# A change to a kernel

A Trainium2 kernel in Tile. Each change is traced through the code before it is run; then its result is given, and at the end why.

## The inputs

From the reference program:

~~~python
kernel_name = 'mk_seq_preln_d2_jaxref_r8_b31a83'
~~~

The reference program's inputs, by name, type and shape:

~~~text
L0_attn_x: float32 [16, 256, 128]
L0_attn_Wqkv: float32 [128, 384]
L0_attn_bqkv: float32 [384]
L0_attn_Wout: float32 [128, 128]
L0_attn_bout: float32 [128]
L0_ffn_wf: float32 [128, 128]
L0_ffn_uf: float32 [128, 128]
L0_ffn_bf: float32 [128]
L0_ffn_wi: float32 [128, 128]
L0_ffn_ui: float32 [128, 128]
L0_ffn_bi: float32 [128]
L0_ffn_wc: float32 [128, 128]
L0_ffn_uc: float32 [128, 128]
L0_ffn_bc: float32 [128]
L0_ffn_wo: float32 [128, 128]
L0_ffn_uo: float32 [128, 128]
L0_ffn_bo: float32 [128]
L0_ffn_in_c: float32 [128]
L1_attn_w_qkv: float32 [384, 128]
L1_attn_w_out: float32 [128, 128]
L1_ffn_Wr: float32 [128, 16]
L1_ffn_br: float32 [16]
L1_ffn_W1: float32 [16, 128, 256]
L1_ffn_b1: float32 [16, 256]
L1_ffn_W2: float32 [16, 256, 128]
L1_ffn_b2: float32 [16, 128]
~~~

## The kernel

This version passes the check below. Parts that the changes do not touch are left out, as marked.

~~~python
import math
from contextlib import ExitStack
import concourse.bass as bass
import concourse.tile as tile
from concourse import mybir
from concourse.masks import make_identity
from concourse._compat import with_exitstack
F32 = mybir.dt.float32
AF = mybir.ActivationFunctionType
ALU = mybir.AluOpType
AX = mybir.AxisListType
PSUM = bass.MemoryType.PSUM
B, S, D = 16, 256, 128
HEADS, HD = 16, 8
NG, GH, ROW = 4, 4, 32
GAP = ROW // HD
P = 128
# ... lines 18 to 25 stand in the diff
def kernel_body(ctx: ExitStack, tc: tile.TileContext, a: dict, out: bass.AP):
    nc = tc.nc
    const = ctx.enter_context(tc.tile_pool(name="const", bufs=1))
    keep = ctx.enter_context(tc.tile_pool(name="keep", bufs=1))
    def load(name, shape, src=None, eng=None):
        t = const.tile(shape, F32, tag=name, name=name)
        (eng or nc.scalar).dma_start(out=t, in_=a[name] if src is None else src)
        return t
    x_in = a["x"].rearrange("b (c p) d -> p b c d", p=P)
    out_v = out.rearrange("b (c p) d -> p b c d", p=P)
    xpool = ctx.enter_context(tc.tile_pool(name="x_in", bufs=4))
    def load_x(b):
        t = xpool.tile([P, NC_, D], F32, tag="x0", name="x0")
        nc.sync.dma_start(out=t, in_=x_in[:, b])
        return t
    AHEAD = 3
    loaded = [load_x(b) for b in range(AHEAD)]
    wq = load("wq", [P, D])
    wk = load("wk", [P, D])
    bq = load("bq", [P, 1])
    bk = load("bk", [P, 1])
    wv = load("wv", [P, D])
    bv = load("bv", [P, 1])
    wo1 = load("wo1", [P, D])
    bo1 = load("bo1", [P, D], a["bo1"].partition_broadcast(P))
    wg = load("wg", [P, 3, D], eng=nc.sync)
    ug = load("ug", [P, 3, D], eng=nc.sync)
    bg = load("bg", [P, 3], eng=nc.sync)
    in_c = load("in_c", [P, 1], eng=nc.sync)
    woT = load("woT", [P, D], eng=nc.sync)
    uoT = load("uoT", [P, D], eng=nc.sync)
    bo = load("bo", [P, D], a["bo"].partition_broadcast(P), eng=nc.sync)
    wq2 = load("wq2", [P, 2, D], eng=nc.sync)
    wkv2 = load("wkv2", [P, 2 * D], eng=nc.sync)
    wo2 = load("wo2", [P, D], eng=nc.sync)
    cosT = load("cosT", [P, S], eng=nc.sync)
    sinT = load("sinT", [P, S], eng=nc.sync)
    cosN = load("cosN", [P, NC_, HD], a["cosN"].rearrange("(c p) d -> p c d", p=P), eng=nc.sync)
    sinN = load("sinN", [P, NC_, HD], a["sinN"].rearrange("(c p) d -> p c d", p=P), eng=nc.sync)
    bmask = load("bmask", [P, D + HEADS], eng=nc.sync)
    desc = load("desc", [P, E], a["desc"].partition_broadcast(P), eng=nc.sync)
# ... lines 67 to 80 stand in the diff
    nc.gpsimd.memset(mhalf, -0.5)
    uh = const.tile([P, 3, D], F32, tag="uh", name="uh")
    nc.vector.tensor_scalar_mul(uh, ug, 0.5)
    uoh = const.tile([P, D], F32, tag="uoh", name="uoh")
    nc.vector.tensor_scalar_mul(uoh, uoT, 0.5)
    bgh = const.tile([P, 3], F32, tag="bgh", name="bgh")
    nc.vector.tensor_scalar_mul(bgh[:, 0:2], bg[:, 0:2], 0.5)
# ... lines 88 to 94 stand in the diff
        ve = small.tile([P, NC_], F32, tag="ln_ve", name="ln_ve")
        rs = small.tile([P, NC_], F32, tag="ln_rs", name="ln_rs")
        for c in range(NC_):
            nc.vector.bn_stats(st[:, c, :], src[:, c, :])
            nc.vector.bn_aggr(mv[:, c, :], st[:, c, :])
        nc.gpsimd.tensor_scalar_add(ve, mv[:, :, 1], EPS)
        nc.gpsimd.tensor_tensor(rs, ve, mhalf, ALU.pow)
        return mv, rs
    def ln_apply(work, src, mv, rs, tag):
        y = work.tile([P, NC_, D], F32, tag=tag, name=tag)
        for c in range(NC_):
            nc.vector.tensor_scalar(
                y[:, c, :], src[:, c, :], mv[:, c, 0:1], rs[:, c : c + 1], ALU.subtract, ALU.mult
            )
        return y
    def layernorm(small, work, src, tag):
        return ln_apply(work, src, *ln_stats(small, src), tag)
    def transposed(ps_pool, src, dst):
        ps = ps_pool.tile([P, 512], F32, tag="misc", name="ps_tr")
# ... lines 114 to 119 stand in the diff
        work = st.enter_context(tc.tile_pool(name="work", bufs=2))
        ppool = st.enter_context(tc.tile_pool(name="probs", bufs=4))
        cpool = st.enter_context(tc.tile_pool(name="carry", bufs=2))
        ps_me = st.enter_context(tc.tile_pool(name="ps_me", bufs=3, space=PSUM))
        ps_x = st.enter_context(tc.tile_pool(name="ps_x", bufs=2, space=PSUM))
        zeros = heads.tile([GH, NG, S], F32, tag="zeros", name="zeros")
        nc.gpsimd.memset(zeros, 0.0)
        ones = heads.tile([GH, NG, S], F32, tag="ones", name="ones")
        nc.gpsimd.memset(ones, 1.0)
        def every(t, step, first):
            return t.rearrange("(p f) g s -> f p g s", f=step)[first]
        qas_all, kas_all = [], []
        for i in range(3):
            for lst, nm in ((qas_all, "qa"), (kas_all, "ka")):
                t = heads.tile([P, NG, S], F32, tag=f"{nm}{i}", name=f"{nm}{i}")
                nc.vector.memset(t, 0.0)
                lst.append(t)
            nc.sync.dma_start(out=every(kas_all[i], ROW, 1), in_=ones)
        vas = []
        for i in range(3):
            t = heads.tile([P, NC_, HEADS, ROW], F32, tag=f"va{i}", name=f"va{i}")
            nc.gpsimd.memset(t, 0.0)
            nc.gpsimd.memset(t[:, :, :, HD : HD + 1], 1.0)
            vas.append(t)
        pb1 = ps_x.tile([P, D], F32, tag="misc", name="pb1")
        nc.tensor.matmul(pb1, lhsT=bv.to_broadcast([P, P]), rhs=wo1, start=True, stop=True)
        bo1v = heads.tile([P, D], F32, tag="bo1v", name="bo1v")
        nc.vector.tensor_tensor(bo1v, pb1, bo1, ALU.add)
        bqs = heads.tile([P, 1], F32, tag="bqs", name="bqs")
        nc.vector.tensor_scalar_mul(bqs, bq, SCALE)
        now = {}
        def stats(b):
            x0 = loaded[b]
            if b + AHEAD < B:
                loaded.append(load_x(b + AHEAD))
            now["ln1", b] = x0, *ln_stats(small, x0)
            xb = now["xb", b] = work.tile([P, NC_, D], F32, tag="xb", name="xb", bufs=5)
            nc.gpsimd.tensor_tensor(
                xb, x0, bo1v.unsqueeze(1).to_broadcast([P, NC_, D]), ALU.add
            )
        def normal(b):
            now["y1", b] = ln_apply(work, *now.pop(("ln1", b)), "ln1")
        def flip(b):
            yT = now["yT", b] = work.tile([P, S], F32, tag="yT", name="yT")
            transposed(ps_x, now.pop(("y1", b)), yT)
        def queries_keys(b):
            yT = now["yT", b]
            qa, ka = qas_all[b % 3], kas_all[b % 3]
            pqk = ps_x.tile([P, 2, S], F32, tag="misc", name="pqk")
            nc.tensor.matmul(pqk[:, 0], lhsT=wq, rhs=yT, start=True, stop=True)
            nc.tensor.matmul(pqk[:, 1], lhsT=wk, rhs=yT, start=True, stop=True)
            qc = work.tile([P, S], F32, tag="qc", name="qc")
            nc.scalar.activation(qc, pqk[:, 0], AF.Identity, bias=bqs, scale=SCALE)
            kc = work.tile([P, S], F32, tag="kc", name="kc")
            nc.scalar.activation(kc, pqk[:, 1], AF.Identity, bias=bk)
            nc.sync.dma_start(out=every(qa, ROW, 1), in_=zeros)
            for g in range(NG):
                rows = slice(g * ROW, (g + 1) * ROW)
                nc.sync.dma_start(out=every(qa, GAP, 0)[:, g], in_=qc[rows])
                nc.sync.dma_start(out=every(ka, GAP, 0)[:, g], in_=kc[rows])
        def values(b):
            yT = now.pop(("yT", b))
            pv = ps_x.tile([P, NC_, HEADS, HD], F32, tag="misc", name="pv")
            for c in range(NC_):
                nc.tensor.matmul(
                    pv[:, c].rearrange("p h d -> p (h d)"),
                    lhsT=yT[:, c * P : (c + 1) * P], rhs=wv, start=True, stop=True,
                )
            nc.scalar.copy(vas[b % 3][:, :, :, 0:HD], pv)
        def scores(bm, im, be, ie):
            pm = psc = None
            if 0 <= bm < B:
                gm, jm = im // 2, 2 * (im % 2)
                qm, km = qas_all[bm % 3], kas_all[bm % 3]
                if im == 0:
                    now["nmax", bm] = small.tile([P, NC_, NG, GH], F32, tag="nmax", name="nmax")
                pm = ps_me.tile([P, 2, NC_, S], F32, tag="me", name="pm")
            if 0 <= be < B:
                ge, je = ie // 2, 2 * (ie % 2)
                qe, ke = qas_all[be % 3], kas_all[be % 3]
                psc = ps_me.tile([P, 2, NC_, S], F32, tag="me", name="psc")
# ... lines 201 to 215 left out
            if pm is not None:
                nc.vector.tensor_reduce(
                    now["nmax", bm][:, :, gm, jm : jm + 2].rearrange("p c j -> p j c"),
                    pm, AX.X, ALU.max, negate=True,
                )
            if psc is not None:
                pr = now["pr", be, ie] = ppool.tile([P, 2, NC_, S], F32, tag="pr", name="pr")
                nc.scalar.activation(pr, psc, AF.Exp)
        def place_maxima(b, half):
            g0 = 2 * half
            pt = ps_x.tile([P, S], F32, tag="misc", name="pt")
            for c in range(NC_):
                nc.tensor.transpose(
                    pt[: 2 * GH, c * P : (c + 1) * P],
                    now["nmax", b][:, c, g0 : g0 + 2, :].rearrange("p g j -> p (g j)"), ident,
                )
            nm = small.tile([2 * GH, S], F32, tag="nmT", name="nmT")
            nc.scalar.copy(nm, pt[: 2 * GH, :])
# ... lines 234 to 237 left out
        def weighted(b, g):
            prs = [now.pop(("pr", b, 2 * g + i)) for i in range(2)]
            av = ps_x.tile([P, S], F32, tag="misc", name="av")
# ... lines 241 to 247 left out
            if g == 0:
                now["oT", b] = work.tile([P, NG, S], F32, tag="oT", name="oT")
            nc.scalar.copy(now["oT", b][:, g], av)
        def divide(b):
            oT = now.pop(("oT", b))
            at = now["at", b] = work.tile([P, NC_, D], F32, tag="at", name="at")
            for c in range(NC_):
                po = ps_x.tile([P, HEADS, ROW], F32, tag="misc", name="po")
                for g in range(NG):
                    nc.tensor.transpose(
                        po[:, GH * g : GH * (g + 1), :].rearrange("p h r -> p (h r)"),
                        oT[:, g, c * P : (c + 1) * P], ident,
                    )
                rden = small.tile([P, HEADS], F32, tag="rden", name="rden")
                nc.vector.reciprocal(rden, po[:, :, HD])
                nc.vector.tensor_tensor(
                    at[:, c].rearrange("p (h d) -> p h d", d=HD), po[:, :, 0:HD],
                    rden.unsqueeze(2).to_broadcast([P, HEADS, HD]), ALU.mult,
                )
        def flip_heads(b):
            aT = now["aT", b] = work.tile([P, S], F32, tag="aT", name="aT")
            transposed(ps_x, now.pop(("at", b)), aT)
        def project(b):
            aT = now.pop(("aT", b))
            po = ps_x.tile([P, NC_, D], F32, tag="misc", name="po")
            for c in range(NC_):
                nc.tensor.matmul(
                    po[:, c], lhsT=aT[:, c * P : (c + 1) * P], rhs=wo1, start=True, stop=True
                )
            nc.vector.tensor_tensor(xr[:, b], po, now.pop(("xb", b)), ALU.add)
            now["ln2", b] = xr[:, b], *ln_stats(small, xr[:, b])
        def normal2(b):
            now["y2", b] = ln_apply(work, *now.pop(("ln2", b)), "ln2")
        def flip2(b):
            transposed(ps_x, now.pop(("y2", b)), xT2[:, b])
        c2 = cpool.tile([P, S], F32, tag="c2", name="c2")
        nc.vector.tensor_scalar_mul(c2, in_c.to_broadcast([P, S]), 2.0)
        now["c2", -1] = c2
        def gate(b, i):
            pg = ps_x.tile([P, S], F32, tag="misc", name="pg")
            nc.tensor.matmul(pg, lhsT=wg[:, i], rhs=xT2[:, b], start=True, stop=False)
            nc.tensor.matmul(pg, lhsT=uh[:, i], rhs=now["c2", b - 1], start=False, stop=True)
            t = now["gate", b, i] = work.tile([P, S], F32, tag=f"gate{i}", name=f"gate{i}")
            nc.scalar.activation(
                t, pg, AF.Tanh, bias=bgh[:, i : i + 1], scale=0.5 if i < 2 else 1.0
            )
        def forget(b):
            t = now["keep", b] = work.tile([P, S], F32, tag="keep_c", name="keep_c")
            nc.vector.scalar_tensor_tensor(
                t, now.pop(("gate", b, 0)), 1.0, now["c2", b - 1], ALU.add, ALU.mult
            )
        def update(b):
            add_c = work.tile([P, S], F32, tag="add_c", name="add_c")
            new = now["c2", b] = cpool.tile([P, S], F32, tag="c2", name="c2")
            nc.vector.scalar_tensor_tensor(
                add_c, now.pop(("gate", b, 1)), 1.0, now.pop(("gate", b, 2)), ALU.add, ALU.mult
            )
            nc.vector.scalar_tensor_tensor(
                new, now.pop(("keep", b)), 0.5, add_c, ALU.mult, ALU.add
            )
        UNITS = (
            ((weighted, -1, 3), (flip, 2), (forget, -2)),
            ((place_maxima, 0, 1), (divide, -1)),
            ((weighted, 0, 0), (flip_heads, -1), (stats, 3)),
            ((queries_keys, 2), (values, 2), (normal, 3)),
            ((weighted, 0, 1), (project, -1)),
            ((place_maxima, 1, 0), (gate, -2, 2), (normal2, -1)),
            ((weighted, 0, 2), (flip2, -1), (update, -2)),
            ((gate, -1, 0), (gate, -1, 1)),
        )
        with tc.manual_schedule():
            for n in range(-3, B + 2):
                for u, steps in enumerate(UNITS):
                    scores(n + 1, u, n, u ^ 1)
                    for step, off, *args in steps:
                        if 0 <= n + off < B:
                            step(n + off, *args)
                if 1 <= n <= 4:
                    load_experts(4 * (n - 1))
        c2 = now["c2", B - 1]
        pc = ps_x.tile([P, NC_, D], F32, tag="misc", name="pc")
        for c in range(NC_):
            nc.tensor.matmul(
                pc[:, c], lhsT=c2[:, c * P : (c + 1) * P], rhs=uoh, start=True, stop=True
            )
        cuo = heads.tile([P, NC_, D], F32, tag="cuo", name="cuo")
        nc.vector.tensor_tensor(cuo, pc, bo.unsqueeze(1).to_broadcast([P, NC_, D]), ALU.add)
        for b in range(0, B, 2):
            ph = ps_x.tile([P, 2, NC_, D], F32, tag="misc", name="ph")
            for i in range(2):
                for c in range(NC_):
                    nc.tensor.matmul(
                        ph[:, i, c], lhsT=xT2[:, b + i, c * P : (c + 1) * P], rhs=woT,
                        start=True, stop=True,
                    )
            z = work.tile([P, 2, NC_ * D], F32, tag="z", name="z")
            nc.vector.tensor_tensor(
                z, ph.rearrange("p i c d -> p i (c d)"),
                cuo.rearrange("p c d -> p (c d)").unsqueeze(1).to_broadcast([P, 2, NC_ * D]),
                ALU.add,
            )
            hh = work.tile([P, 2, NC_ * D], F32, tag="hh", name="hh")
            nc.scalar.activation(hh, z, AF.Tanh)
            nc.gpsimd.tensor_tensor(
                xr[:, b : b + 2].rearrange("p i c d -> p (i c d)"),
                xr[:, b : b + 2].rearrange("p i c d -> p (i c d)"),
                hh.rearrange("p i x -> p (i x)"), ALU.add,
# ... lines 355 to 366 stand in the diff
            e = work.tile([P, n], F32, tag=tag + "_e", name=tag + "_e")
            nc.scalar.activation(e, m, AF.Exp)
            f = work.tile([P, n], F32, tag=tag + "_f", name=tag + "_f")
            nc.vector.scalar_tensor_tensor(f, src, 0.0, e, ALU.max, ALU.add)
            return f
        def batch(b):
            y = layernorm(small, work, xr[:, b], "ln3")
            yield
            yT = work.tile([P, S], F32, tag="yT", name="yT")
            transposed(ps_x, y, yT)
            yield
            pq = ps_q.tile([P, 2, S], F32, tag="pq", name="pq")
            for i in range(2):
                nc.tensor.matmul(pq[:, i], lhsT=wq2[:, i], rhs=yT, start=True, stop=True)
            qc = work.tile([P, S], F32, tag="qc", name="qc")
            nc.vector.tensor_tensor(qc, pq[:, 0], cosT, ALU.mult)
            qs = work.tile([P, S], F32, tag="qs", name="qs")
            nc.vector.tensor_tensor(qs, pq[:, 1], sinT, ALU.mult)
            qr = work.tile([P, S], F32, tag="qr", name="qr")
            nc.gpsimd.tensor_tensor(qr, qc, qs, ALU.add)
            qf = elu1(qr, S, "qe")
            yield
            pkv = ps_k.tile([P, NC_, 2, D], F32, tag="pkv", name="pkv")
            for c in range(NC_):
                nc.tensor.matmul(
                    pkv[:, c].rearrange("p i d -> p (i d)"),
                    lhsT=yT[:, c * P : (c + 1) * P], rhs=wkv2, start=True, stop=True,
                )
            v1 = work.tile([P, NC_, D + 1], F32, tag="v1", name="v1")
            nc.gpsimd.memset(v1[:, :, D : D + 1], 1.0)
            nc.scalar.copy(v1[:, :, 0:D], pkv[:, :, 1, :])
            half = HD // 2
            kc_ = work.tile([P, NC_, HEADS, HD], F32, tag="kc", name="kc")
            ks_ = work.tile([P, NC_, HEADS, HD], F32, tag="ks", name="ks")
            pk = pkv[:, :, 0, :].rearrange("p c (h d) -> p c h d", d=HD)
            nc.vector.tensor_tensor(
                kc_, pk, cosN.unsqueeze(2).to_broadcast([P, NC_, HEADS, HD]), ALU.mult
            )
            nc.vector.tensor_tensor(
                ks_[:, :, :, 0:half], pk[:, :, :, half:HD],
                sinN[:, :, 0:half].unsqueeze(2).to_broadcast([P, NC_, HEADS, half]), ALU.mult,
            )
            nc.vector.tensor_tensor(
                ks_[:, :, :, half:HD], pk[:, :, :, 0:half],
                sinN[:, :, half:HD].unsqueeze(2).to_broadcast([P, NC_, HEADS, half]), ALU.mult,
            )
            kr = work.tile([P, NC_ * D], F32, tag="kr", name="kr")
            nc.gpsimd.tensor_tensor(
                kr, kc_.rearrange("p c h d -> p (c h d)"), ks_.rearrange("p c h d -> p (c h d)"),
                ALU.add,
            )
            kf = elu1(kr, NC_ * D, "ke")
            yield
            pkw = ps_n.tile([P, 512], F32, tag="pn", name="pkw")
            for c in range(NC_):
                nc.tensor.matmul(
                    pkw[:, : D + 1], lhsT=kf[:, c * P : (c + 1) * P], rhs=v1[:, c, :],
                    start=(c == 0), stop=(c == NC_ - 1),
                )
            kvd = work.tile([P, D + HEADS], F32, tag="kvd", name="kvd")
            nc.vector.tensor_tensor(kvd[:, 0:D], pkw[:, 0:D], bmask[:, 0:D], ALU.mult)
            nc.vector.tensor_scalar(
                kvd[:, D : D + HEADS], bmask[:, D : D + HEADS], pkw[:, D : D + 1], None, ALU.mult
            )
            yield
            pn = ps_n.tile([P, 512], F32, tag="pn", name="pn")
            pnv = pn[:, : NC_ * (D + HEADS)].rearrange("p (c x) -> p c x", c=NC_)
            for c in range(NC_):
                nc.tensor.matmul(
                    pnv[:, c], lhsT=qf[:, c * P : (c + 1) * P], rhs=kvd, start=True, stop=True
                )
            den = small.tile([P, NC_, HEADS], F32, tag="den", name="den")
            nc.vector.tensor_scalar_max(den, pnv[:, :, D : D + HEADS], 1e-6)
            rden = small.tile([P, NC_, HEADS], F32, tag="rden", name="rden")
            nc.vector.reciprocal(rden, den)
            at = work.tile([P, NC_, D], F32, tag="at", name="at")
            nc.vector.tensor_tensor(
                at.rearrange("p c (h d) -> p c h d", d=HD),
                pnv[:, :, 0:D].rearrange("p c (h d) -> p c h d", d=HD),
                rden.unsqueeze(3).to_broadcast([P, NC_, HEADS, HD]), ALU.mult,
            )
            yield
            aT = work.tile([P, S], F32, tag="aT", name="aT")
            transposed(ps_x, at, aT)
            yield
            po = ps_x.tile([P, NC_, D], F32, tag="misc", name="po")
            for c in range(NC_):
                nc.tensor.matmul(
                    po[:, c], lhsT=aT[:, c * P : (c + 1) * P], rhs=wo2, start=True, stop=True
# ... lines 456 to 582 stand in the diff
    g = {k: np.asarray(v) for k, v in inp.items()}
    a = {"x": g["L0_attn_x"]}
    w, bias = g["L0_attn_Wqkv"], g["L0_attn_bqkv"]
    a["wq"], a["wk"], a["wv"] = w[:, :D], w[:, D : 2 * D], w[:, 2 * D :]
    a["bq"], a["bk"], a["bv"] = (bias[i * D : (i + 1) * D, None] for i in range(3))
    a["wo1"], a["bo1"] = g["L0_attn_Wout"], g["L0_attn_bout"]
    gates = ("f", "i", "c")
    a["wg"] = np.stack([g[f"L0_ffn_w{i}"].T for i in gates], 1)
    a["ug"] = np.stack([g[f"L0_ffn_u{i}"].T for i in gates], 1)
    a["bg"] = np.stack([g[f"L0_ffn_b{i}"] for i in gates], 1)
    a["in_c"] = g["L0_ffn_in_c"][:, None]
    a["woT"], a["uoT"], a["bo"] = g["L0_ffn_wo"].T, g["L0_ffn_uo"].T, g["L0_ffn_bo"]
    w = g["L1_attn_w_qkv"].T
    wq = w[:, :D].reshape(D, HEADS, 2, HD // 2)
    a["wq2"] = np.stack([wq.reshape(D, D), wq[:, :, ::-1].reshape(D, D)], 1)
    a["wkv2"] = w[:, D:]
    a["wo2"] = g["L1_attn_w_out"].T
    inv = (1.0 / f(10000.0) ** (np.arange(0, HD, 2, dtype=f) / f(HD))).astype(f)
    ang = np.arange(S, dtype=f)[:, None] * inv[None, :]
    cos, sin = np.cos(ang).astype(f), np.sin(ang).astype(f)
    a["cosN"] = np.concatenate([cos, cos], 1)
    a["sinN"] = np.concatenate([-sin, sin], 1)
    a["cosT"] = np.tile(a["cosN"].T * f(HD**-0.5), (HEADS, 1))
    a["sinT"] = np.tile(a["sinN"].T * f(HD**-0.5), (HEADS, 1))
    head = np.arange(D) // HD
    a["bmask"] = np.concatenate(
        [head[:, None] == head[None, :], head[:, None] == np.arange(HEADS)[None, :]], 1
# ... lines 610 to 617 stand in the diff
    from concourse.bass_utils import run_bass_kernel_spmd as _run
    nc = _bacc.Bacc("TRN2", target_bir_lowering=False, num_devices=1)
    laid = _laid_out(inputs)
    arrays = {f"in_{k}_dram": v for k, v in laid.items()}
    args = {
        k: nc.dram_tensor(f"in_{k}_dram", v.shape, F32, kind="ExternalInput").ap()
        for k, v in laid.items()
    }
    out = nc.dram_tensor("out_dram", (B, S, D), F32, kind="ExternalOutput").ap()
    with tile.TileContext(nc) as tc:
        kernel_body(tc, args, out)
    r = _run(nc, [arrays], core_ids=[0])
    return r.results[0]["out_dram"]
~~~

## The check

Each version is built for the chip and then run in the instruction-level simulator with its race detector on. The run must end, and the outputs must be finite and agree with the reference within bounds. A version can fail by a data race, a semaphore race, a deadlock, NaN or inf, wrong values, a read of memory that it has not written, or a refusal by the build. The simulator fills memory that was never written with NaN and refuses most reads of bytes that still belong to an earlier tile. Tile gives a tile its slot at its first write; tiles of one tag take their slots in the order in which the code first writes them, while other ready work may be reordered; a deadlock over slots is found when the kernel is built.

## Change 1, to the kernel above

~~~diff
--- before.py
+++ after.py
@@ -18,8 +18,13 @@
 NC_ = S // P
 E, H, NHC = 16, 256, 2
 TT = 512
-NTT = B * S // TT
-TPT = TT // P
+NT = B * S // P
+GT = 8
+SLOTS = B * S
+NBLK = 2 * NT + E
+ROWX = D + 2
+WCAT = NHC + H + NHC * D
+AWAY = float(1 << 20)
 SCALE = 1.0 / math.sqrt(HD)
 EPS = 1e-5
 @with_exitstack
@@ -67,14 +72,17 @@
     wr = load("wr", [P, E], eng=nc.sync)
     br = load("br", [P, E], a["br"].partition_broadcast(P), eng=nc.sync)
     b2 = load("b2", [E, D], eng=nc.sync)
-    b1 = load("b1", [P, E, NHC], eng=nc.sync)
-    w1 = const.tile([P, E, H], F32, tag="w1", name="w1")
-    w2 = const.tile([P, E, NHC, D], F32, tag="w2", name="w2")
+    before = load("before", [P, P], eng=nc.sync)
+    upto = load("upto", [E, E], eng=nc.sync)
+    steps128 = load("steps128", [E * 2, 1], eng=nc.sync)
+    numbers = load("numbers", [P, 1], eng=nc.sync)
+    numbers128 = load("numbers128", [P, 1], eng=nc.sync)
+    first_row = load("first_row", [P, E], a["first_row"].partition_broadcast(P), eng=nc.sync)
+    which = load("which", [P, E], a["which"].partition_broadcast(P), eng=nc.sync)
+    wx = const.tile([P, E, WCAT], F32, tag="wx", name="wx")
+    W1_AT, W2_AT = NHC, NHC + H
     def load_experts(e):
-        nc.sync.dma_start(out=w1[:, e : e + 4], in_=a["W1"][e : e + 4].rearrange("e d h -> d e h"))
-        nc.sync.dma_start(
-            out=w2[:, e : e + 4], in_=a["W2"][e : e + 4].rearrange("e (c p) o -> p e c o", p=P)
-        )
+        nc.sync.dma_start(out=wx[:, e : e + 4], in_=a["wx"][:, e : e + 4])
     ident = const.tile([P, P], F32, tag="ident", name="ident")
     make_identity(nc, ident)
     mhalf = const.tile([P, NC_], F32, tag="mhalf", name="mhalf")
@@ -88,7 +96,8 @@
     nc.vector.tensor_copy(bgh[:, 2:3], bg[:, 2:3])
     xr = keep.tile([P, B, NC_, D], F32, tag="xr", name="xr")
     xT2 = keep.tile([P, B, S], F32, tag="xT", name="xT2")
-    comb = keep.tile([P, B * NC_, E], F32, tag="comb", name="comb")
+    xd = tc.dram_tile([E * SLOTS, ROWX], F32, name="xd")
+    zd = tc.dram_tile([2 * SLOTS, D], F32, name="zd")
     def ln_stats(small, src):
         st = small.tile([P, NC_, 6], F32, tag="ln_st", name="ln_st")
         mv = small.tile([P, NC_, 2], F32, tag="ln_mv", name="ln_mv")
@@ -114,6 +123,9 @@
         for c in range(NC_):
             nc.tensor.transpose(ps[:, c * P : (c + 1) * P], src[:, c, :], ident)
         nc.scalar.copy(dst, ps[:, :S])
+    def apart(ins, group):
+        tc.declare_no_dep(ins.ins, group=group, reason="distinct rows")
+        tc.add_to_no_dep_group(group, ins.ins)
     with ExitStack() as st:
         heads = st.enter_context(tc.tile_pool(name="heads", bufs=1))
         small = st.enter_context(tc.tile_pool(name="small", bufs=3))
@@ -355,12 +367,20 @@
             )
     with ExitStack() as st:
         small = st.enter_context(tc.tile_pool(name="small1", bufs=4))
-        work = st.enter_context(tc.tile_pool(name="work1", bufs=4))
+        work = st.enter_context(tc.tile_pool(name="work1", bufs=3))
         ps_x = st.enter_context(tc.tile_pool(name="ps_x1", bufs=2, space=PSUM))
         ps_q = st.enter_context(tc.tile_pool(name="ps_q1", bufs=2, space=PSUM))
-        ps_k = st.enter_context(tc.tile_pool(name="ps_k1", bufs=2, space=PSUM))
-        ps_n = st.enter_context(tc.tile_pool(name="ps_n1", bufs=2, space=PSUM))
-        xT4 = keep.tile([P, B, S], F32, tag="xT", name="xT4")
+        ps_k = st.enter_context(tc.tile_pool(name="ps_k1", bufs=1, space=PSUM))
+        ps_n = st.enter_context(tc.tile_pool(name="ps_n1", bufs=1, space=PSUM))
+        ps_r = st.enter_context(tc.tile_pool(name="ps_r1", bufs=2, space=PSUM))
+        gpool = st.enter_context(tc.tile_pool(name="group", bufs=2))
+        tok = const.tile([P, 2, NT], mybir.dt.int32, tag="tok", name="tok")
+        nc.gpsimd.iota(tok, pattern=[[SLOTS, 2], [P, NT]], base=0, channel_multiplier=1)
+        ones = const.tile([P, P], F32, tag="ones", name="ones")
+        nc.gpsimd.memset(ones, 1.0)
+        seen = const.tile([P, E], F32, tag="seen", name="seen")
+        nc.gpsimd.memset(seen, 0.0)
+        groups = {}
         def elu1(src, n, tag):
             m = work.tile([P, n], F32, tag=tag + "_m", name=tag + "_m")
             nc.vector.tensor_scalar_min(m, src, 0.0)
@@ -456,127 +476,228 @@
                 )
             x3 = work.tile([P, NC_, D], F32, tag="x3", name="x3")
             nc.vector.tensor_tensor(x3, po, xr[:, b], ALU.add)
-            y = layernorm(small, work, x3, "ln4")
+            q, i = divmod(b, GT // NC_)
+            if i == 0:
+                groups[q] = (
+                    gpool.tile([P, 2, GT, ROWX], F32, tag="rows", name="rows"),
+                    ps_r.tile([P, 2, GT, E], F32, tag="pl", name="pl"),
+                )
+            rows, pl = groups[q]
+            i *= NC_
+            y = rows[:, 0, i : i + NC_, 0:D]
+            mv, rs = ln_stats(small, x3)
+            for c in range(NC_):
+                nc.vector.tensor_scalar(
+                    y[:, c, :], x3[:, c, :], mv[:, c, 0:1], rs[:, c : c + 1],
+                    ALU.subtract, ALU.mult,
+                )
             nc.gpsimd.tensor_tensor(xr[:, b], x3, y, ALU.add)
-            yield
-            transposed(ps_x, y, xT4[:, b])
+            nc.scalar.copy(rows[:, 1, i : i + NC_, 0:D], y)
+            yield
+            yT = work.tile([P, S], F32, tag="yT4", name="yT4")
+            transposed(ps_x, y, yT)
+            for c in range(NC_):
+                nc.tensor.matmul(
+                    pl[:, 0, i + c], lhsT=yT[:, c * P : (c + 1) * P], rhs=wr, start=True, stop=True
+                )
+            if i + NC_ == GT:
+                yield
+                yield from route(q)
+        def route(q):
+            rows, pl = groups.pop(q)
+            def rt(tag, *dims):
+                return gpool.tile([P, *dims], F32, tag=tag, name=tag)
+            def over_e(v):
+                return v.unsqueeze(2).to_broadcast([P, GT, E])
+            lg, tmp, p2 = rt("lg", GT, E), rt("tmp", GT, E), rt("p2", GT, E)
+            oh = rt("oh", 2, GT, E)
+            m1, m2, s1 = rt("m1", GT), rt("m2", GT), rt("s1", GT)
+            def first_best(p, m, o):
+                nc.vector.tensor_reduce(m, p, AX.X, ALU.max)
+                nc.vector.tensor_tensor(tmp, p, over_e(m), ALU.is_equal)
+                nc.vector.tensor_tensor(
+                    tmp, tmp, desc.unsqueeze(1).to_broadcast([P, GT, E]), ALU.mult
+                )
+                nc.vector.tensor_reduce(s1, tmp, AX.X, ALU.max)
+                nc.vector.tensor_tensor(o, tmp, over_e(s1), ALU.is_equal)
+            nc.vector.tensor_tensor(lg, pl[:, 0], br.unsqueeze(1).to_broadcast([P, GT, E]), ALU.add)
+            first_best(lg, m1, oh[:, 0])
+            nc.vector.scalar_tensor_tensor(p2, oh[:, 0], -3e38, lg, ALU.mult, ALU.add)
+            first_best(p2, m2, oh[:, 1])
+            yield
+            sums = rt("sums", GT + 1, E)
+            nc.vector.tensor_copy(sums[:, 0], seen)
+            both = rt("both", GT, E)
+            nc.vector.tensor_tensor(both, oh[:, 0], oh[:, 1], ALU.add)
+            for i in range(GT):
+                nc.vector.tensor_tensor(sums[:, i + 1], sums[:, i], both[:, i], ALU.add)
+            nc.vector.tensor_copy(seen, sums[:, GT])
+            rk = pl[:, 1]
+            nc.tensor.matmul(rk, lhsT=before, rhs=both, start=True, stop=False)
+            nc.tensor.matmul(rk, lhsT=ones, rhs=sums[:, 0:GT], start=False, stop=True)
+            e2, w1 = rt("e2", GT), rt("w1", GT)
+            nc.vector.tensor_tensor(m2, m2, m1, ALU.subtract)
+            nc.scalar.activation(e2, m2, AF.Exp)
+            nc.vector.tensor_scalar_add(w1, e2, 1.0)
+            nc.vector.reciprocal(w1, w1)
+            nc.vector.tensor_copy(rows[:, 0, :, D + 1], w1)
+            nc.vector.tensor_tensor(rows[:, 1, :, D + 1], e2, w1, ALU.mult)
+            nc.vector.tensor_copy(
+                rows[:, :, :, D].bitcast(mybir.dt.int32), tok[:, :, q * GT : (q + 1) * GT]
+            )
+            yield
+            place = rt("place", GT, E)
+            nc.vector.tensor_tensor(
+                place, rk, first_row.unsqueeze(1).to_broadcast([P, GT, E]), ALU.add
+            )
+            sel = rt("sel", 2, GT, E)
+            nc.vector.tensor_tensor(
+                sel, oh, place.unsqueeze(1).to_broadcast([P, 2, GT, E]), ALU.mult
+            )
+            slot = rt("slot", 2, GT)
+            nc.vector.tensor_reduce(slot, sel, AX.X, ALU.add)
+            sloti = gpool.tile([P, 2, GT], mybir.dt.int32, tag="sloti", name="sloti")
+            nc.vector.tensor_copy(sloti, slot)
+            for i in range(GT):
+                for c in range(2):
+                    put = nc.gpsimd.indirect_dma_start(
+                        xd, bass.IndirectOffsetOnAxis(ap=sloti[:, c, i : i + 1], axis=0),
+                        rows[:, c, i, :], None,
+                    )
+                    apart(put, "rows")
+                yield
         running, waiting = [], [batch(b) for b in range(B)]
         while running or waiting:
             if waiting and len(running) < 4:
                 running.append(waiting.pop(0))
             running = [r for r in running if next(r, r) is not r]
-        NT = B * NC_
-        work = st.enter_context(tc.tile_pool(name="route", bufs=1))
-        pl = ps_q.tile([P, NT, E], F32, tag="pq", name="pl")
-        xf = xT4.rearrange("p b s -> p (b s)")
-        for t in range(NT):
-            nc.tensor.matmul(
-                pl[:, t], lhsT=xf[:, t * P : (t + 1) * P], rhs=wr, start=True, stop=True
-            )
-        def rt(tag, last=E):
-            return work.tile([P, NT, last] if last else [P, NT], F32, tag=tag, name=tag)
-        def over_e(v):
-            return v.unsqueeze(2).to_broadcast([P, NT, E])
-        lg, pr = rt("lg"), rt("pr")
-        s1, s2, m1, m2 = rt("s1", 0), rt("s2", 0), rt("m1", 0), rt("m2", 0)
-        nc.vector.tensor_tensor(lg, pl, br.unsqueeze(1).to_broadcast([P, NT, E]), ALU.add)
-        nc.vector.tensor_reduce(s1, lg, AX.X, ALU.max)
-        nc.vector.tensor_tensor(lg, lg, over_e(s1), ALU.subtract)
-        nc.scalar.activation(pr, lg, AF.Exp)
-        nc.vector.tensor_reduce(s2, pr, AX.X, ALU.add)
-        nc.vector.reciprocal(s2, s2)
-        nc.vector.tensor_tensor(pr, pr, over_e(s2), ALU.mult)
-        def first_best(p, m, oh, tmp):
-            nc.vector.tensor_reduce(m, p, AX.X, ALU.max)
-            nc.vector.tensor_tensor(tmp, p, over_e(m), ALU.is_equal)
-            nc.vector.tensor_tensor(
-                tmp, tmp, desc.unsqueeze(1).to_broadcast([P, NT, E]), ALU.mult
-            )
-            nc.vector.tensor_reduce(s1, tmp, AX.X, ALU.max)
-            nc.vector.tensor_tensor(oh, tmp, over_e(s1), ALU.is_equal)
-        oh1, oh2, tmp, p2 = rt("oh1"), rt("oh2"), rt("tmp"), rt("p2")
-        first_best(pr, m1, oh1, tmp)
-        nc.vector.scalar_tensor_tensor(p2, oh1, -2.0, pr, ALU.mult, ALU.add)
-        first_best(p2, m2, oh2, tmp)
-        nc.vector.tensor_tensor(s2, m1, m2, ALU.add)
-        nc.vector.tensor_scalar_max(s2, s2, 1e-9)
-        nc.vector.reciprocal(s2, s2)
-        nc.vector.tensor_tensor(m1, m1, s2, ALU.mult)
-        nc.vector.tensor_tensor(m2, m2, s2, ALU.mult)
-        nc.vector.tensor_tensor(oh1, oh1, over_e(m1), ALU.mult)
-        nc.vector.tensor_tensor(oh2, oh2, over_e(m2), ALU.mult)
-        nc.vector.tensor_tensor(comb, oh1, oh2, ALU.add)
+        def tiny(tag, *dims, dt=F32):
+            return const.tile(list(dims), dt, tag=tag, name=tag)
+        def pst(name, *dims):
+            return ps_x.tile(list(dims), F32, tag="misc", name=name)
+        pcount = pst("pcount", P, E)
+        nc.tensor.matmul(pcount, lhsT=ones, rhs=seen, start=True, stop=True)
+        count = tiny("count", P, E)
+        nc.vector.tensor_copy(count, pcount)
+        more = tiny("more", 2 * E, E)
+        nc.vector.tensor_scalar(more, count[: 2 * E], steps128, None, ALU.is_gt)
+        pnb = pst("pnb", E, P)
+        nc.tensor.matmul(pnb, lhsT=more, rhs=ones[: 2 * E], start=True, stop=True)
+        nb = tiny("nb", E, P)
+        nc.vector.tensor_copy(nb, pnb)
+        pend = pst("pend", P, E)
+        nc.tensor.matmul(pend, lhsT=nb, rhs=upto, start=True, stop=True)
+        end = tiny("end", P, 1 + E)
+        nc.vector.memset(end[:, 0:1], 0.0)
+        nc.vector.tensor_copy(end[:, 1:], pend)
+        after = tiny("after", P, 1 + E)
+        nc.vector.tensor_scalar(after, end, numbers, None, ALU.is_le)
+        mine = tiny("mine", P, E)
+        nc.vector.tensor_tensor(mine, after[:, 0:E], after[:, 1:], ALU.subtract)
+        look = tiny("look", P, 3, E)
+        gone = tiny("gone", P, E)
+        nc.vector.tensor_scalar(
+            gone, end[:, 0:E], -float(P), numbers128, ALU.mult, ALU.add
+        )
+        nc.vector.tensor_tensor(look[:, 0], which, mine, ALU.mult)
+        nc.vector.tensor_tensor(look[:, 1], first_row, gone, ALU.add)
+        nc.vector.tensor_tensor(look[:, 2], count, gone, ALU.subtract)
+        nc.vector.tensor_tensor(
+            look[:, 1:3], look[:, 1:3], mine.unsqueeze(1).to_broadcast([P, 2, E]), ALU.mult
+        )
+        of_block = tiny("of_block", P, 3)
+        nc.vector.tensor_reduce(of_block, look, AX.X, ALU.add)
+        pw = pst("pw", P, 2, P)
+        nc.tensor.matmul(
+            pw[:, 0], lhsT=of_block[:, 0:1].to_broadcast([P, P]), rhs=ident, start=True, stop=True
+        )
+        nc.tensor.matmul(
+            pw[:, 1], lhsT=of_block[:, 1:2].to_broadcast([P, P]), rhs=ident, start=True, stop=True
+        )
+        where = tiny("where", 1, 2, NBLK, dt=mybir.dt.int32)
+        nc.vector.tensor_copy(where, pw[0:1, :, 0:NBLK])
+        pleft = pst("pleft", P, P)
+        nc.tensor.matmul(
+            pleft, lhsT=of_block[:, 2:3].to_broadcast([P, P]), rhs=ident, start=True, stop=True
+        )
+        past = tiny("past", P, NBLK, dt=mybir.dt.int32)
+        nc.vector.tensor_scalar(past, pleft[:, 0:NBLK], numbers, AWAY, ALU.is_le, ALU.mult)
+        pown = pst("pown", E, P)
+        nc.tensor.transpose(pown, mine, ident)
+        own = tiny("own", E, P)
+        nc.vector.tensor_copy(own, pown)
     with ExitStack() as st:
         work = st.enter_context(tc.tile_pool(name="work2", bufs=4))
-        yp = st.enter_context(tc.tile_pool(name="y2", bufs=2))
+        ps_t = st.enter_context(tc.tile_pool(name="ps_t", bufs=2, space=PSUM))
         ps_h = st.enter_context(tc.tile_pool(name="ps_h", bufs=3, space=PSUM))
-        ps_b = st.enter_context(tc.tile_pool(name="ps_b", bufs=2, space=PSUM))
-        ps_y = st.enter_context(tc.tile_pool(name="ps_y", bufs=2, space=PSUM))
-        ps_o = st.enter_context(tc.tile_pool(name="ps_o", bufs=1, space=PSUM))
-        xf = xT4.rearrange("p b s -> p (b s)")
-        def finish(t, py):
-            yT = yp.tile([P, TT], F32, tag="yT", name="yT")
-            nc.scalar.copy(yT, py)
-            yield
-            po = ps_o.tile([P, TPT, D], F32, tag="po", name="po")
-            for c in range(TPT):
-                nc.tensor.transpose(po[:, c, :], yT[:, c * P : (c + 1) * P], ident)
-            fin = yp.tile([P, TPT * D], F32, tag="fin", name="fin")
-            nb = TT // S
+        ps_y = st.enter_context(tc.tile_pool(name="ps_y", bufs=3, space=PSUM))
+        now = {}
+        def fetch(k):
+            at = nc.sync.value_load(where[0:1, 1, k : k + 1], min_val=0, max_val=E * SLOTS - P)
+            xs = now["xs", k] = work.tile([P, ROWX], F32, tag="xs", name="xs", bufs=8)
+            nc.sync.dma_start(out=xs, in_=xd[bass.ds(at, P), :])
+        def weights(k):
+            e = nc.vector.value_load(where[0:1, 0, k : k + 1], min_val=0, max_val=E - 1)
+            w = now["w", k] = work.tile([P, WCAT], F32, tag="w", name="w")
+            nc.vector.tensor_copy(
+                w, wx[:, bass.ds(e, 1), :].rearrange("p o w -> p (o w)")
+            )
+        def flip(k):
+            pt = ps_t.tile([P, P], F32, tag="pt", name="pt")
+            nc.tensor.transpose(pt, now["xs", k][:, 0:D], ident)
+            xT = now["xT", k] = work.tile([P, P], F32, tag="xT", name="xT")
+            nc.scalar.copy(xT, pt)
+        def first(k):
+            w, xT = now["w", k], now.pop(("xT", k))
+            ph = ps_h.tile([P, NHC, P], F32, tag="ph", name="ph")
+            h = now["h", k] = work.tile([P, NHC, P], F32, tag="h", name="h")
+            for c in range(NHC):
+                nc.tensor.matmul(
+                    ph[:, c], lhsT=w[:, W1_AT + c * P : W1_AT + (c + 1) * P], rhs=xT,
+                    start=True, stop=True,
+                )
+            for c in range(NHC):
+                nc.scalar.activation(h[:, c], ph[:, c], AF.Gelu, bias=w[:, c : c + 1])
+        def second(k):
+            w, h, xs = now.pop(("w", k)), now.pop(("h", k)), now.pop(("xs", k))
+            py = ps_y.tile([P, D], F32, tag="py", name="py")
+            nc.tensor.matmul(
+                py, lhsT=own[:, k : k + 1].to_broadcast([E, P]), rhs=b2, start=True, stop=False
+            )
+            for c in range(NHC):
+                nc.tensor.matmul(
+                    py, lhsT=h[:, c], rhs=w[:, W2_AT + c * D : W2_AT + (c + 1) * D],
+                    start=False, stop=(c == NHC - 1),
+                )
+            zs = work.tile([P, D], F32, tag="zs", name="zs", bufs=8)
+            nc.vector.tensor_scalar(zs, py, xs[:, D + 1 : D + 2], None, ALU.mult)
+            to = work.tile([P, 1], mybir.dt.int32, tag="to", name="to", bufs=8)
             nc.vector.tensor_tensor(
-                fin, po.rearrange("p c d -> p (c d)"),
-                xr[:, t * nb : (t + 1) * nb].rearrange("p b c d -> p (b c d)"), ALU.add,
-            )
-            nc.sync.dma_start(
-                out=out_v[:, t * nb : (t + 1) * nb],
-                in_=fin.rearrange("p (b c d) -> p b c d", b=nb, c=NC_),
-            )
-        second, LAG = [], 2
-        ending = iter(())
-        for t in range(NTT):
-            xt = xf[:, t * TT : (t + 1) * TT]
-            pc = ps_o.tile([P, TT], F32, tag="po", name="pcomb")
-            for c in range(TPT):
-                nc.tensor.transpose(
-                    pc[:E, c * P : (c + 1) * P], comb[:, t * TPT + c, :], ident
-                )
-            cT = yp.tile([E, TT], F32, tag="cT", name="cT")
-            nc.vector.tensor_copy(cT, pc[:E, :])
-            py = ps_y.tile([P, TT], F32, tag="py", name="py")
-            def add_second(e, hc, hw, t=t, py=py, cT=cT):
-                nc.tensor.matmul(
-                    py, lhsT=w2[:, e, hc, :], rhs=hw, start=(e == 0 and hc == 0), stop=False
-                )
-                if e == E - 1 and hc == NHC - 1:
-                    nc.tensor.matmul(py, lhsT=b2, rhs=cT, start=False, stop=True)
-                    return finish(t, py)
-                return None
-            for e in range(E):
-                pb = ps_b.tile([P, TT], F32, tag="pb", name="pb")
-                for c in range(TPT):
-                    nc.tensor.transpose(
-                        pb[:, c * P : (c + 1) * P],
-                        comb[:, t * TPT + c, e : e + 1].to_broadcast([P, P]),
-                        ident,
-                    )
-                for hc in range(NHC):
-                    ph = ps_h.tile([P, TT], F32, tag="ph", name="ph")
-                    nc.tensor.matmul(
-                        ph, lhsT=w1[:, e, hc * P : (hc + 1) * P], rhs=xt, start=True, stop=True
-                    )
-                    hg = work.tile([P, TT], F32, tag="hg", name="hg")
-                    nc.scalar.activation(hg, ph, AF.Gelu, bias=b1[:, e, hc : hc + 1])
-                    hw = work.tile([P, TT], F32, tag="hw", name="hw")
-                    nc.vector.tensor_tensor(hw, hg, pb, ALU.mult)
-                    next(ending, None)
-                    second.append((add_second, e, hc, hw))
-                    if len(second) > LAG:
-                        f, *args = second.pop(0)
-                        ending = f(*args) or ending
-        for f, *args in second:
-            ending = f(*args) or ending
-        for _ in ending:
-            pass
+                to, xs[:, D : D + 1].bitcast(mybir.dt.int32), past[:, k : k + 1], ALU.max
+            )
+            put = nc.gpsimd.indirect_dma_start(
+                zd, bass.IndirectOffsetOnAxis(ap=to, axis=0), zs, None,
+                bounds_check=2 * SLOTS - 1, oob_is_err=False,
+            )
+            apart(put, "results")
+        with tc.manual_schedule():
+            for k in range(-4, NBLK + 1):
+                for step, off in ((fetch, 4), (weights, 2), (flip, 1), (first, 0), (second, -1)):
+                    if 0 <= k + off < NBLK:
+                        step(k + off)
+        z_v = zd.rearrange("(i b c p) d -> i p b c d", i=2, b=B, c=NC_)
+        NB = 2
+        for b in range(0, B, NB):
+            zz = []
+            for i in range(2):
+                z = work.tile([P, NB, NC_, D], F32, tag=f"z{i}", name=f"z{i}")
+                nc.sync.dma_start(out=z, in_=z_v[i, :, b : b + NB])
+                zz.append(z)
+            sm = work.tile([P, NB, NC_, D], F32, tag="sm", name="sm")
+            nc.vector.tensor_tensor(sm, zz[0], xr[:, b : b + NB], ALU.add)
+            fin = work.tile([P, NB, NC_, D], F32, tag="fin", name="fin")
+            nc.vector.tensor_tensor(fin, sm, zz[1], ALU.add)
+            nc.sync.dma_start(out=out_v[:, b : b + NB], in_=fin)
 def _laid_out(inp):
     import numpy as np
     f = np.float32
@@ -610,8 +731,21 @@
     ).astype(f)
     a["desc"] = np.arange(E, 0, -1).astype(f)
     a["wr"], a["br"] = g["L1_ffn_Wr"], g["L1_ffn_br"]
-    a["W1"], a["W2"], a["b2"] = g["L1_ffn_W1"], g["L1_ffn_W2"], g["L1_ffn_b2"]
-    a["b1"] = g["L1_ffn_b1"].reshape(E, NHC, P).transpose(2, 0, 1)
+    a["b2"] = g["L1_ffn_b2"]
+    a["wx"] = np.concatenate(
+        [
+            g["L1_ffn_b1"].reshape(E, NHC, P).transpose(2, 0, 1),
+            g["L1_ffn_W1"].transpose(1, 0, 2),
+            g["L1_ffn_W2"].reshape(E, NHC, P, D).transpose(2, 0, 1, 3).reshape(P, E, NHC * D),
+        ],
+        2,
+    )
+    n = np.arange(P, dtype=f)
+    a["before"] = (n[:, None] < n[None, :]).astype(f)
+    a["upto"] = (n[:E, None] <= n[None, :E]).astype(f)
+    a["steps128"] = P * n[: 2 * E, None]
+    a["numbers"], a["numbers128"] = n[:, None], P * n[:, None]
+    a["first_row"], a["which"] = SLOTS * n[:E], n[:E]
     return {k: np.ascontiguousarray(v) for k, v in a.items()}
 def kernel(**inputs):
     import concourse.bacc as _bacc
~~~

### Trace

1. Hunks in order.
 - Constants: `NTT`/`TPT` go; `NT`=32, `GT`=8, `SLOTS`=4096, `NBLK`=80, `ROWX`=130, `WCAT`=514, `AWAY`=2^20 arrive.
 - Loads: `b1`, `w1`, `w2` become one `wx`; seven small constants are added.
 - `comb` becomes the DRAM tiles `xd` [65536,130] and `zd` [8192,128]. The helper `apart` is added.
 - Phase two: `work1` 4→3, `ps_k1` and `ps_n1` 2→1, new `ps_r1`, `gpool`, `tok`, `ones`, `seen`.
 - `batch` fills `rows` and `pl`, then `route` scatters to `xd`; block tables follow.
 - Phase three becomes 80 blocks of fetch, weights, flip, first, second, then a sum of `zd` halves.
 - Host: the arrays to match.

2. Names. `wx` holds b1 at 0:2, W1 at 2:258 and W2 at 258:514, and the host concatenates in that order. `W1_AT`=2 and `W2_AT`=258 agree. 16·514·4 = 32896 B equals the old 32768 plus 128 for `b1`. Every new `load` name has a host key.

3. PSUM. `pl` is 2·8·16·4 = 1024 B, one bank. Phase two: 2+2+1+1+2 = 8 banks. Phase three: 2+3+3 = 8. Both fit exactly.

4. Can the one-slot pools stall? `pkv` is written and fully read inside one stage. `pkw` is read by the two `kvd` lines before its yield, and `pn` before its own. Each user finishes before the next is written in code order, so one slot suffices.

5. Does `work1` at 3 break with four batches running? The longest-lived tile is `qf`: written in stage 3, last read in stage 6. In the round where batch b is at stage 3, b-3 is at most at stage 6 and stands earlier in `running`, so its `pn` matmul is traced first. `yT` lives through stages 2 to 4, needing two. Starts are at least one round apart because a round appends one batch.

6. `rows`, two slots, four groups. Batches 0–3 start in rounds 0–3. A plain batch ends in its ninth round; a group's last batch has 20 stages, with the puts in stages 12–19.
 - Batch 3 puts in rounds 14–21. Batch 8 starts in round 19 and first writes group 2 in round 26: free.
 - Batch 7 starts in round 18 and puts in rounds 29–36. Batch 12 starts in round 29 and first writes group 3 in round 36, the round of batch 7's last put. Batch 7 stands earlier in the list, so its put comes first in code. The margin is zero rounds but the order holds.

7. `rk` accumulation in the `pl` bank. The logit matmuls each use `start=True, stop=True` and nothing there accumulates. The `rk` pair is `start=True` then `start=False`. The PSUM page of the Trainium skill warns that another `first_mm` in the bank would clear the bits; group q's logits are already issued before `route(q)`, and the next group has another bank. No clear comes between them.

8. Ranks. `before` gives the count of lower partitions in one tile; `ones` against `sums[:,0:GT]` gives the totals of earlier tiles and groups, since `sums[:,0]` is the old `seen`. The result is an exclusive rank below 4096, plus `first_row` = 4096e. The largest slot is 65535, exact in fp32. Two picks of a token go to different experts, so destination rows are distinct, as `apart` claims.

9. Weights. exp(m2−m1)/(1+exp(m2−m1)) and its complement equal the old renormalised pair. Ties are settled by `desc` as before. Columns 0:D, D and D+1 of both halves of `rows` are all written before the puts. Token numbers reach 8191; int32 through the fp32 lane is exact.

10. Block tables. `more` has 32 steps of 128, so `nb` = ceil(count/128) up to 32. `upto` gives inclusive ends; `mine[k,e]` is 1 when end[e] ≤ k < end[e+1]. At most 80 blocks. For k=0, gone=0 and `at` is expert 0's first row. For a block past the end `mine` is all zero: expert 0, row 0, left 0, so every `past` is 2^20 and nothing lands. The largest `at` is 65536−128, equal to `max_val`.

11. Phase-three slots. In trip k=40: fetch 44, weights 42, flip 41, first 40, second 39. `w` lives for 39..42, four slots; `w(38)` was last read in the trip before. `xs` lives for 39..44, six of eight. Trip −4 does only fetch 0; trip 80 does only second 79. No instruction waits on a later one of its own queue.

12. Order through DRAM. The puts are declared free only against their own group. A `fetch` is in neither group, so it keeps its dependence on the `xd` puts; the final `z_v` loads likewise on the `zd` puts. How the builder treats the group internally is not shown. All 8192 rows of `zd` get one write, since every token is placed twice.

13. Are unwritten rows read? Yes. `in_=xd[bass.ds(at, P), :]` takes 128 rows, while an expert's last block holds count mod 128. No line clears `xd`. If the DRAM holds NaN, those rows of `xs` are NaN.
 - Does it spread? `transpose` is the PE's transpose mode. Taken as movement, bad row p becomes column p of `xT`, then column p of `h`, then row p of `py` and `zs`. Taken as a plain sum against `ident`, 0·NaN would ruin all 128 rows. The TensorE page gives both a transpose mode and `in.T @ identity`; the Trainium skill does not say what a NaN does there.
 - Does it land? `to` is the max of the row's bits and `past`. For p ≥ left, `past` is 2^20, above 8191. `bounds_check=2 * SLOTS - 1, oob_is_err=False` drops the row. No bad value reaches `zd` if the transpose moves data.
 What remains is whether the check objects to NaN in dead lanes, or to the DRAM read itself.

14. Operands. `where[0:1]`, `past`, `own` and `more` start at partition 0. GpSimd touches no PSUM in the new lines: the puts read SBUF and `xr` is SBUF. `py` is scaled by an SBUF pointer, one PSUM tensor input. K=16 for `own` against `b2` matches.

15. Weighing. Indexing, slots, banks and accumulation close. The riskiest access is `fetch` over the unwritten tail rows of `xd`; the line closing it for the output is the bounds-checked scatter with `past`, which discards exactly those rows. The forecast is a pass, with NaN in the tail rows, then a never-written read, as the failures to expect otherwise.

Verdict before the run: it passes the check (chance of passing: 60 in 100).

### Result

The version produced NaN or inf.

~~~text
NonfiniteError: xd_157 has 12350 nan elements, 74.21875%
~~~

## Trying a fix

Step 13 of the trace found this. The named `xd_157` is `xd`: 12350 at 74.21875% makes the read 16640 = 128·130 elements, one `fetch`, in which 95 rows of 130 are NaN and 33 rows written. Zeros must stand in `xd` before the puts.

~~~diff
--- before.py
+++ after.py
@@ -98,4 +98,11 @@
     xT2 = keep.tile([P, B, S], F32, tag="xT", name="xT2")
     xd = tc.dram_tile([E * SLOTS, ROWX], F32, name="xd")
+    blank = const.tile([P, ROWX], F32, tag="blank", name="blank")
+    nc.gpsimd.memset(blank, 0.0)
+    def clear_rows(e):
+        nc.sync.dma_start(
+            out=xd[e * SLOTS : (e + 1) * SLOTS, :].rearrange("(p r) w -> p r w", p=P),
+            in_=blank.unsqueeze(1).to_broadcast([P, SLOTS // P, ROWX]),
+        )
     zd = tc.dram_tile([2 * SLOTS, D], F32, name="zd")
     def ln_stats(small, src):
@@ -337,4 +344,6 @@
                 if 1 <= n <= 4:
                     load_experts(4 * (n - 1))
+                if 0 <= n < E:
+                    clear_rows(n)
         c2 = now["c2", B - 1]
         pc = ps_x.tile([P, NC_, D], F32, tag="misc", name="pc")
~~~

Sixteen clears of 4096 rows cover all of `xd` before any put in code, and none is in the group "rows", so the puts should wait. A tail row then holds token 0, and `past` still sends it out of bounds. `blank` adds 520 bytes per partition. Open risks are that space, the repeated source of the DMA, how the group treats the clears, and a fault later in phase three that the NaN read hid. Chance of passing: 77 in 100.

The patched version passed the check.

The run confirms that `xd` is written before every fetch and that `blank` fits; no chip ran it. The patch cures the fault and keeps the routing. If the transpose only moves data, the clears change no value of the output: they make the load read written memory, which is what the check asks for. It gives up 65536 row writes where the puts fill 8192. "Zeros must stand in `xd` before the puts" is too strong: the rows read need finite values before the `fetch`. No other printed place needs mending.

## Why change 1 failed

The deciding rule comes from the check: unwritten memory holds NaN, and a version fails by NaN or by a read of memory that it has not written. Dropping rows later through `past` does not help, because the DMA's source is already NaN. Before the change the experts read `xT4` in SBUF, which `transposed` filled for every token.

Harm on a chip is unclear: stale rows stay in their own token lanes and are dropped by the bounds check if the transpose only moves data.

The trace in hindsight. Step 13 found the right read and the right rows, then put them to the wrong test and left open whether the check objects to the read. It wrote "If the DRAM holds NaN" and argued that "No bad value reaches `zd`". The check already said that never-written memory is NaN and that a read of memory not written fails. The harmlessness of dead lanes was thus no defence.

A trial count would have settled it: any expert whose count is not a multiple of 128 leaves an unwritten tail in its last block, and no printed line of the failing version clears `xd`.

Step 15 then forecast a pass, naming the scatter with `past` as the line that closes the access for the output. That line acts on the store, after the load. The open question about the transpose was also no ground for a pass, since the load comes before it.

Step 10 says the idle blocks read expert 0, row 0. That is a further read of 128 rows, some unwritten if expert 0 has fewer than 128 tokens, which step 13 did not count; the patched version covers it too, since it clears all of `xd`.

Step 5 has a slip that does not bear on the failure: with starts at least one round apart, batch b-3 is at least at stage 6, not "at most". Its conclusion that three slots suffice still holds.

To carry over. When a change gathers variable-length groups into DRAM and reads them back in fixed blocks, check that every row that any block reads, the tail of a last block and an idle block's rows included, is written before the load; discarding those rows at the store does not make the read sound under this check.
